# A change to a kernel

A Trainium2 kernel in Tile. Each change is traced through the code before it is run; then its result is given, and at the end why.

## The kernel

This version passes the check below. Parts that the changes do not touch are left out, as marked.

~~~python
from contextlib import ExitStack
import numpy as np
import concourse.bass as bass
import concourse.tile as tile
from concourse import mybir
from concourse._compat import with_exitstack
F32 = mybir.dt.float32
F16 = mybir.dt.float16
F32R = mybir.dt.float32r
BF = mybir.dt.bfloat16
I32 = mybir.dt.int32
AF = mybir.ActivationFunctionType
ALU = mybir.AluOpType
AX = mybir.AxisListType
ENG = mybir.EngineType
PSUM = bass.MemoryType.PSUM
DRAM = bass.MemoryType.DRAM
W = 32
J = 3
EG = 128 * J
SG = 4
B = 8
F = 64
H = 4
D = H * F
C_EA, C_H, XW = 5, 69, 134
CL = 18
CW = 65 + CL
BIG = float(2.0 ** 100)
SLACK = 64
LN_EPS = 1e-5
BN_EPS = 1e-5
SM_EPS = 1e-16
DW = 12
DT_ = 10
DE = 128 * DT_
DENSE = 0.45
LEAD = 6
RING = 24
BUDGET = 1600
def plan(N, E):
    NB = N // 128 + 1
    NG = -(-E // EG)
    lo, hi = [], []
    for g in range(NG):
        nom = (g * EG * N) // E
        lo.append(max(0, min(nom - SLACK, NB * 128 - W)))
        hi.append(max(0, min(nom + SLACK, NB * 128 - W)))
    return NB, NG, lo, hi
def plan1(N, E):
    NB, NG, _, _ = plan(N, E)
    ng = min(NG, -(-int(NG * (1 - DENSE)) // SG) * SG)
    e0 = ng * EG
    nb = max(0, -(-(E - e0) // DE))
    lo, hi = [], []
    for k in range(nb):
        nom = ((e0 + k * DE) * N) // E
        lo.append(max(0, min(nom - SLACK, NB * 128)))
        hi.append(max(0, min(nom + SLACK, NB * 128)))
    return ng, nb, lo, hi
@with_exitstack
def gnn_kernel(ctx, tc, N, E, x_in, src_in, dst_in, dstp_in, dstn_in, base_in, lohi_in, srcd_in, dstd_in, strd_in, strp_in, based_in,
# ... lines 63 to 65 left out
    NB, NG, LO, HI = plan(N, E)
    NG1, ND, DLO, DHI = plan1(N, E)
    NTD = ND * DT_
    NDP = based_in.shape[1]
    NA = max(NB * DW, 128)
    NP = NB * 128
    NT = NG * J
    NGP = base_in.shape[1]
    SP = [ENG.SP]
    const = ctx.enter_context(tc.tile_pool(name="const", bufs=1))
    res = ctx.enter_context(tc.tile_pool(name="res", bufs=1))
    dram = ctx.enter_context(tc.tile_pool(name="dram", bufs=1, space=DRAM))
    first = ExitStack()
    TH = dram.tile([NP, F], F32, name="TH")
    TH1 = dram.tile([NP, F], F32, name="TH1")
    XR = dram.tile([NP, 3, D], BF, name="XR")
    TAB = [dram.tile([NP, H * CW], F32, name=f"TAB{i}") for i in range(2)]
    SAB = [dram.tile([NP, F], F32, name=f"SAB{i}") for i in range(2)]
    SDB = [dram.tile([NP + 128, F], F32, name=f"SDB{i}") for i in range(2)]
    DT = dram.tile([NT, 128], BF, name="DT")
    FT = dram.tile([2, NT, 128], BF, name="FT")
    cst = const.tile([128, 547], F32, name="cst")
# ... lines 88 to 93 left out
    identb = const.tile([128, 128], BF, name="identb")
    nc.vector.tensor_copy(identb[:], ident[:])
    ones = const.tile([128, 128], F32, name="ones")
    nc.vector.memset(ones[:], 1.0)
    onesb = const.tile([96, 128], BF, name="onesb")
    nc.vector.memset(onesb[:], 1.0)
    srcs = res.tile([128, NT], I32, name="srcs")
    nc.sync.dma_start(srcs[:], src_in)
    base_i = res.tile([1, NGP], I32, name="base_i")
    delta = res.tile([128, NG, J], BF, name="delta")
    last = res.tile([128, NG, J], BF, name="last")
    wcat = const.tile([128, D], F32, name="wcat")
    nc.scalar.dma_start(wcat[:], wcat_in)
    wl2 = const.tile([128, 2, F], F32, name="wl2")
    nc.scalar.dma_start(wl2[:], wl2_in)
    wr = const.tile([66, D], F32, name="wr")
    nc.scalar.dma_start(wr[:], wr_in)
    attz = const.tile([128, 2, 47], F32, name="attz")
    nc.scalar.dma_start(attz[:], attz_in)
    w1 = const.tile([128, F], F32, name="w1")
    nc.scalar.dma_start(w1[:], w1_in)
    b1b = const.tile([128, F], F32, name="b1b")
    nc.scalar.dma_start(b1b[:], b1_in.partition_broadcast(128))
    gbb = const.tile([128, 2, F], F32, name="gbb")
    nc.scalar.dma_start(gbb[:], gb_in.partition_broadcast(128))
    tmp = ctx.enter_context(ExitStack())
    tp = tmp.enter_context(tc.tile_pool(name="tmp", bufs=1))
    wec = tp.tile([128, D], F32, name="wec")
    nc.scalar.dma_start(wec[:], wec_in)
    whi = const.tile([128, D], F32R, name="whi")
    nc.vector.tensor_copy(whi[:], wec[:])
    wlo = const.tile([128, D], F32R, name="wlo")
    nc.vector.tensor_tensor(wlo[:], wec[:], whi[:], ALU.subtract)
    boutb = tp.tile([128, 5, F], F32, name="boutb")
    nc.scalar.dma_start(boutb[:], bout_in.partition_broadcast(128))
    browb = tp.tile([128, 2, D], F32, name="browb")
    nc.scalar.dma_start(browb[:], brow_in.partition_broadcast(128))
    bself = tp.tile([128, D], F32, name="bself")
    nc.vector.tensor_tensor(bself[:], browb[:, 0], browb[:, 1], ALU.add)
    def parts(row, n, name):
        p = const.tile([96, n], BF, name=name)
        nc.vector.memset(p[:], 0.0)
        r = tp.tile([1, n], F32, name=name + "_r")
        nc.vector.tensor_copy(r[:], row)
        for q in range(3):
            nc.vector.tensor_copy(p[32 * q:32 * q + 1, :], r[:])
            if q < 2:
                nc.vector.tensor_tensor(r[:], r[:], p[32 * q:32 * q + 1, :], ALU.subtract)
        return p
    bparts = parts(bself[0:1], D, "bparts")
    wself = const.tile([128, D], F32, name="wself")
    nc.vector.tensor_copy(wself[64:128], wcat[64:128])
    nc.vector.tensor_tensor(wself[0:64], wcat[0:64], wr[0:64], ALU.add)
    bout = tp.tile([128, F], F32, name="bout")
# ... lines 148 to 151 left out
    zero = const.tile([128, H * CW], F32, name="zero")
    nc.vector.memset(zero[:], 0.0)
    h0 = res.tile([128, NB, F], F32, name="h0")
    out0 = res.tile([128, NB, F], F32, name="out0")
    rdeg = res.tile([128, NB], F32, name="rdeg")
    h1 = h0
    if ND:
        based_i = res.tile([1, NDP], I32, name="based_i")
        dval = res.tile([128, NTD], F32, name="dval")
        dpos = res.tile([128, NTD], F32, name="dpos")
        dplc = res.tile([DT_ * DW, ND], F32, name="dplc")
    flag = res.tile([1, 2], I32, name="flag")
    def bank(pool, tag, dt=F32):
        n = 512 if dt == F32 else 1024
        return pool.tile([128, n], dt, name=tag, tag=tag)
    halves = {}
    def half():
        if halves.get("of") is not psm:
            halves.update(of=psm, bank=bank(psm, "misc"), n=0)
        halves["n"] += 1
        n = 256 * (halves["n"] % 2)
        return halves["bank"][:, n:n + 256]
    def turn(out_, in_, idn):
        nc.tensor.transpose(out_, in_, idn)
    early = ExitStack()
    psm = early.enter_context(tc.tile_pool(name="psm0", bufs=2, space=PSUM))
    with tc.tile_pool(name="pre", bufs=1) as pre:
        bi = pre.tile([1, NGP], I32, name="bi")
        nc.sync.dma_start(bi[:], base_in)
        lohi = pre.tile([1, 2, NGP], F32, name="lohi")
        nc.sync.dma_start(lohi[:], lohi_in)
        di = pre.tile([128, NT], I32, name="di")
        nc.sync.dma_start(di[:], dst_in)
        bf = pre.tile([1, NGP], F32, name="bf")
# ... lines 186 to 189 left out
        df = pre.tile([128, NG, J], F32, name="df")
# ... lines 191 to 200 left out
        bad = pre.tile([1, 4], F32, name="bad")
        cnt = pre.tile([128, 1], F32, name="cnt")
        ff = pre.tile([128, 2, NT], BF, name="ff")
        dn = pre.tile([128, NT], I32, name="dn")
        nc.sync.dma_start(dn[:], dstp_in)
        dq_ = pre.tile([128, NT], F32, name="dq_")
        nc.vector.tensor_tensor(dq_[:], di[:], dn[:], ALU.subtract)
        nc.vector.tensor_scalar(ff[:, 0], dq_[:], -BIG, None, ALU.mult)
        ok = pre.tile([128, NT], F32, name="ok")
# ... lines 210 to 213 left out
        dn2 = pre.tile([128, NT], I32, name="dn2")
# ... lines 215 to 218 left out
        for c in range(0, NT, 128):
# ... lines 220 to 223 left out
            dts = pre.tile([128, 3, 128], BF, name="dts", bufs=3)
# ... lines 225 to 233 left out
        if NG > 2:
            dd = pre.tile([1, NGP], F32, name="dd")
# ... lines 236 to 239 left out
        if ND:
            def add_bad(v):
                nc.vector.tensor_tensor(bad[:, 0:1], bad[:, 0:1], v, ALU.add)
            def inside(v, n, m, top):
                t = pre.tile([128, m], F32, name="in_t")
                nc.vector.tensor_scalar(t[:n], v, 0.0, None, ALU.is_ge)
                nc.vector.scalar_tensor_tensor(t[:n], v, float(top), t[:n], ALU.is_lt, ALU.mult, accum_out=cnt[:n])
                pc = bank(psm, "misc")
                nc.tensor.matmul(pc[0:1, 0:1], cnt[:n], ones[:n, 0:1], start=True, stop=True)
                nc.vector.tensor_scalar(bad[:, 1:2], pc[0:1, 0:1], float(n * m), None, ALU.is_lt)
                add_bad(bad[:, 1:2])
            bdi = pre.tile([1, NDP], I32, name="bdi")
            nc.sync.dma_start(bdi[:], based_in)
            lhd = pre.tile([1, 2, NDP], F32, name="lhd")
            nc.sync.dma_start(lhd[:], lohid_in)
            bdf = pre.tile([1, NDP], F32, name="bdf")
            nc.vector.tensor_copy(bdf[:], bdi[:])
            nc.vector.tensor_tensor(bdf[:], bdf[:], lhd[:, 0], ALU.max)
            nc.vector.tensor_tensor(bdf[:], bdf[:], lhd[:, 1], ALU.min)
            nc.vector.tensor_copy(based_i[:], bdf[:])
            if ND > 2:
                db2 = pre.tile([1, NDP], F32, name="db2")
                nc.vector.tensor_tensor(db2[:, :ND - 2], bdf[:, 2:ND], bdf[:, :ND - 2], ALU.subtract)
                nc.vector.tensor_scalar(db2[:, :ND - 2], db2[:, :ND - 2], 128.0, None, ALU.is_lt, op1=ALU.add,
                                        accum_out=bad[:, 1:2])
                add_bad(bad[:, 1:2])
            sdi = pre.tile([128, NTD], I32, name="sdi")
            nc.sync.dma_start(sdi[:], srcd_in)
            ddi = pre.tile([128, NTD], I32, name="ddi")
            nc.sync.dma_start(ddi[:], dstd_in)
            tdi = pre.tile([128, NTD], I32, name="tdi")
            nc.sync.dma_start(tdi[:], strd_in.partition_broadcast(128))
            tpi = pre.tile([DT_ * DW, ND], I32, name="tpi")
            nc.sync.dma_start(tpi[:], strp_in)
            q = pre.tile([128, NTD], I32, name="dq")
# ... lines 275 to 278 left out
            d1 = pre.tile([128, NTD], F32, name="d1")
            d2 = pre.tile([128, NTD], F32, name="d2")
            nc.vector.tensor_copy(d1[:], ddi[:])
            nc.vector.tensor_copy(d2[:], tdi[:])
            nc.vector.tensor_tensor(d1[:], d1[:], d2[:], ALU.subtract)
            inside(d1[:], 128, NTD, DW)
            nc.vector.scalar_tensor_tensor(dval[:], dval[:], float(DW), d1[:], ALU.mult, ALU.add)
            pb = bank(psm, "misc")
            nc.tensor.matmul(pb[:DT_ * DW, :ND], ones[0:1, :DT_ * DW], bdf[:, :ND], start=True, stop=True)
            nc.vector.tensor_copy(dplc[:], tpi[:])
            nc.vector.tensor_tensor(dplc[:], dplc[:], pb[:DT_ * DW, :ND], ALU.subtract)
            nc.vector.tensor_scalar(dplc[:], dplc[:], cst[:DT_ * DW, 418:419], None, ALU.add)
            inside(dplc[:], DT_ * DW, ND, 128)
# ... lines 292 to 295 left out
    def norm(wk, xv, hv, nb):
        s = wk.tile([128, nb], F32, name="ln_s")
        nc.vector.tensor_reduce(s[:], xv, AX.X, ALU.add)
        nc.vector.tensor_scalar(s[:], s[:], 1.0 / F, None, ALU.mult)
        xc = wk.tile([128, nb, F], F32, name="ln_xc")
        nc.vector.tensor_tensor(xc[:], xv, s[:].unsqueeze(2).to_broadcast([128, nb, F]), ALU.subtract)
        sq = wk.tile([128, nb, F], F32, name="ln_sq")
        nc.scalar.activation(sq[:], xc[:], AF.Square)
        v = wk.tile([128, nb], F32, name="ln_v")
# ... lines 305 to 310 left out
    CH = 14
    with tc.tile_pool(name="ln", bufs=2) as wk:
        for c in range(0, NB, CH):
            nb = min(CH, NB - c)
            xc = wk.tile([128, CH, F], F32, name="xc", bufs=4)
            nc.sync.dma_start(xc[:, :nb, :], x_in.rearrange("(b p) f -> p b f", p=128)[:, c:c + nb, :])
            hv = h0[:, c:c + nb, :]
            norm(wk, xc[:, :nb, :], hv, nb)
            nc.sync.dma_start(TH.rearrange("(b p) w -> p b w", p=128)[:, c:c + nb, :], hv)
    def bc(ap, n):
        a = [list(q) for q in ap.ap]
        return bass.AP(ap.tensor, ap.offset, [a[0], [0, n]] + a[1:])
    neu = zero[:]
    z64 = zero[:, :64]
    def init0(c, n):
        for i in range(2):
            nc.sync.dma_start(TAB[i].rearrange("(b p) w -> p b w", p=128)[:, c:c + n, :], bc(neu, n))
    def init1(c, n):
        for i in range(2):
            nc.scalar.dma_start(SAB[i].rearrange("(b p) w -> p b w", p=128)[:, c:c + n, :], bc(z64, n))
    early.close()
    ps = first.enter_context(tc.tile_pool(name="ps", bufs=1, space=PSUM))
    psy = first.enter_context(tc.tile_pool(name="psy", bufs=2, space=PSUM))
    psm = first.enter_context(tc.tile_pool(name="psm", bufs=1, space=PSUM))
    hts = [const.tile([66, 128], F32, name=f"hts{i}") for i in range(2)]
    for t in hts:
        nc.vector.memset(t[:], 1.0)
    def xr_block(wk, b):
        yield 0, 0
        pt = half()
        turn(pt[:64, :128], h0[:, b, :], ident[:])
        ht = hts[b % 2]
        nc.scalar.copy(ht[0:64, :], pt[:64, :128])
        yield 335, 2
        px = half()
        nc.tensor.matmul(px[:, :D], ht[:], wr[:], start=True, stop=True)
        xr = wk.tile([128, 3, D], BF, name="xr")
        rr = wk.tile([128, D], F32, name="rr")
        nc.scalar.copy(xr[:, 0, :], px[:, :D])
        nc.vector.tensor_tensor(rr[:], px[:, :D], xr[:, 0, :], ALU.subtract)
        yield 335, 2
        nc.scalar.copy(xr[:, 1, :], rr[:])
        nc.vector.tensor_tensor(xr[:, 2, :], rr[:], xr[:, 1, :], ALU.subtract)
        nc.sync.dma_start(XR[b * 128:(b + 1) * 128], xr[:])
    class Group:
        pass
    def att_load(wk, g, dtb, base):
        s = Group()
        s.g, s.gx, s.base, s.dtb = g, gx[:, g % RING], base, dtb
        s.xrw = wk.tile([96, D], BF, name="xrw", bufs=6)
        nc.sync.dma_start(s.xrw[:], XR[bass.ds(base, W)].rearrange("n q c -> q n c"))
        return s
    def att_hot(wk, pair):
        q, n = pair[0].g % SG, len(pair)
        oh = wk.tile([96, 2 * EG], BF, name="oh", bufs=3)
        nc.vector.tensor_scalar(oh[:, :n * EG], pair[0].dtb[:, q * EG:(q + n) * EG], nrow[:96], None, ALU.is_equal)
        for k, s in enumerate(pair):
            s.oh = oh[:, k * EG:(k + 1) * EG]
    def att_turn_x(wk, s):
        px = bank(ps, "xt")
        for j in range(J):
            turn(px[:, 128 * j:128 * (j + 1)], s.gx[:, j, C_EA:C_EA + 128], ident[:])
        s.xh = wk.tile([128, EG], F32R, name="xh", bufs=3)
        nc.scalar.copy(s.xh[:], px[:, :EG])
        s.xl = wk.tile([128, EG], F32R, name="xl", bufs=3)
        nc.vector.tensor_tensor(s.xl[:], px[:, :EG], s.xh[:], ALU.subtract)
    def att_lin(wk, s):
        py = psy.tile([128, 2, 512], F32, name="y", tag="y")
        for hf in range(2):
            nc.tensor.matmul(py[:, hf, :EG], s.xrw[:, 128 * hf:128 * (hf + 1)], s.oh, start=True, stop=False)
            for k, (w, x) in enumerate(((whi, s.xh), (wlo, s.xh), (whi, s.xl))):
                nc.tensor.matmul(py[:, hf, :EG], w[:, 128 * hf:128 * (hf + 1)], x[:], start=False, stop=(k == 2))
        t = wk.tile([128, 2, EG], F32, name="t", bufs=2)
        nc.scalar.mul(t[:], py[:, :, :EG], 0.2)
        s.lr = wk.tile([128, 2, EG], F32, name="lr", bufs=3)
        nc.vector.tensor_tensor(s.lr[:], py[:, :, :EG], t[:], ALU.max)
    def att_score(pair, S, k, end):
        for hf in range(2):
            for u in range(2):
                c = 32 * (2 * u + hf)
                nc.tensor.matmul(S[c:c + 32, :EG], attz[:, hf, 15 - k:47 - k], pair[min(u, len(pair) - 1)].lr[:, hf, :],
                                 start=(k == 0), stop=end)
    def soft_copy(wk, t):
        t.s = wk.tile([128, EG], F32, name="s", bufs=1)
        nc.scalar.copy(t.s[:], t.S[:, :EG])
    def soft_scan(wk, t):
        t.f = wk.tile([128, EG], F32, name="f", bufs=1)
        nc.vector.tensor_tensor_scan(t.f[:], t.fl[:, 0], t.s[:], -BIG, ALU.add, ALU.max)
        t.m = wk.tile([128, EG], F32, name="m", bufs=1)
        nc.vector.tensor_tensor_scan(t.m[:, ::-1], t.fl[:, 1, ::-1], t.f[:, ::-1], -BIG, ALU.add, ALU.max)
        nc.vector.tensor_tensor(t.s[:], t.s[:], t.m[:], ALU.subtract)
    def soft_turn_m(wk, t):
        pm = bank(ps, "o")
        for j in range(J):
            turn(pm[:, 128 * j:128 * (j + 1)], t.m[:, 128 * j:128 * (j + 1)], ident[:])
        nk = (t.n + 1) // 2
        t.mt = wk.tile([128, J, 2, B // 2, H], F32, name="mt")
        nc.scalar.copy(t.mt.rearrange("p j u k h -> p (j u) h k")[:, :, :, :nk],
                       pm[:, :EG].rearrange("p (c h k) -> p c h k", h=H, k=16)[:, :, :, :nk])
    def soft_max_out(t):
        for u in range(min(2, t.n)):
            nk = (t.n - u + 1) // 2
            g = t.g0 + u
            for j in range(J):
                nc.vector.tensor_tensor(
                    gx[:, g % RING:g % RING + 2 * nk - 1:2, j, 0:H], t.mt[:, j, u, :nk],
                    last[:, g:g + 2 * nk - 1:2, j].unsqueeze(2).to_broadcast([128, nk, H]), ALU.mult)
    def soft_exp(wk, t):
        nc.scalar.activation(t.f[:], t.s[:], AF.Exp)
    def soft_turn_e(wk, t):
        pe = bank(ps, "o")
        for j in range(J):
            turn(pe[:, 128 * j:128 * (j + 1)], t.f[:, 128 * j:128 * (j + 1)], ident[:])
        nk = (t.n + 1) // 2
        t.et = wk.tile([128, B // 2, J * 2 * H], F32, name="et")
        nc.scalar.copy(t.et[:, :nk].rearrange("p k c -> p c k"),
                       pe[:, :EG].rearrange("p (c k) -> p c k", k=16)[:, :, :nk])
    def att_weigh(wk, t, k):
        g, n = t.g0 + 2 * k, min(2, t.n - 2 * k)
        a = Group()
        a.g, a.n = g, n
        a.s0 = wk.tile([128, J, 2, W], F32, name="s0")
# ... lines 433 to 437 left out
        a.wg = wk.tile([128, J * 2, H, W], F32, name="wg", bufs=2)
# ... lines 439 to 442 left out
    def att_sum(wk, a, sts):
        po = bank(ps, "o")
        for u in range(a.n):
            x = gx[:, (a.g + u) % RING]
            for j in range(J):
                for h in range(H):
                    nc.tensor.matmul(po[32 * h:32 * h + W, CW * u + 65:CW * (u + 1)], a.s0[:, j, u],
                                     x[:, j, CL * h:CL * (h + 1)], start=(j == 0), stop=(j == J - 1))
            for j in range(J):
                nc.tensor.matmul(po[:, CW * u:CW * u + 65], a.wg[:, 2 * j + u].rearrange("p h n -> p (h n)"),
                                 x[:, j, C_H:XW], start=(j == 0), stop=(j == J - 1))
        o = wk.tile([128, 2, CW], F32, name="o", bufs=4)
        nc.scalar.copy(o[:, :a.n].rearrange("p u c -> p (u c)"), po[:, :CW * a.n])
        for u in range(a.n):
            g = a.g + u
            nc.sync.dma_start(TAB[g % 2][bass.ds(sts[g].base, W)].rearrange("n (h c) -> h n c", h=H), o[:, u])
    def att_node(wk, hb, tabs, ob, rdb):
        yield 0, 4
        G = wk.tile([128, 2, H, CW], F32, name="G", bufs=4)
        for i in range(2):
            nc.sync.dma_start(G[:, i].rearrange("p h c -> p (h c)"), tabs[i])
        yield 450, 4
        ls = wk.tile([128, H * CL], F32, name="ls")
        hx = wk.tile([128, 128], F32, name="hx", bufs=3)
        nc.vector.tensor_tensor(ls.rearrange("p (h c) -> p h c", h=H), G[:, 0, :, 65:CW], G[:, 1, :, 65:CW], ALU.add)
        nc.vector.tensor_scalar(rdb, ls[:, 4:5], 1.0, None, ALU.max)
        nc.vector.reciprocal(rdb, rdb)
        nc.vector.tensor_scalar(hx[:, 64:128], ls[:, C_EA:C_H], rdb, None, ALU.mult)
        nc.scalar.copy(hx[:, 0:64], hb)
        yield 0, 2
        pt = half()
        turn(pt[:, :128], hx[:], ident[:])
        hxt = wk.tile([128, 128], F32, name="hxt")
        nc.scalar.copy(hxt[:], pt[:, :128])
        yield 335, 2
        py = half()
        for hf in range(2):
            c = slice(128 * hf, 128 * (hf + 1))
            nc.tensor.matmul(py[:, c], bparts[:, c], onesb[:], start=True, stop=False)
            nc.tensor.matmul(py[:, c], wself[:, c], hxt[:], start=False, stop=True)
        t = wk.tile([128, D], F32, name="yt")
        nc.scalar.mul(t[:], py[:, :D], 0.2)
        nc.vector.tensor_tensor(t[:], py[:, :D], t[:], ALU.max)
        yield 300, 2
        pn = half()
        for hf in range(2):
            nc.tensor.matmul(pn[:, 2 * hf:2 * hf + 2], t[:, 128 * hf:128 * (hf + 1)], attz[:, hf, 15:47:16],
                             start=True, stop=True)
        w = wk.tile([128, 3, H], F32, name="w", bufs=3)
        nc.vector.tensor_scalar(w[:, 0:2], G[:, :, :, 64], 0.5, -BIG, ALU.is_lt, ALU.mult)
        nc.vector.tensor_tensor(w[:, 0:2], w[:, 0:2], G[:, :, 0, 65:69], ALU.add)
        nc.vector.tensor_copy(w[:, 2], pn[:, 0:H])
        nm = wk.tile([128, H], F32, name="nm")
        nc.vector.tensor_reduce(nm[:], w.rearrange("p i h -> p h i"), AX.X, ALU.max)
        nc.vector.tensor_tensor(w[:], w[:], nm[:].unsqueeze(1).to_broadcast([128, 3, H]), ALU.subtract)
        yield 420, 2
        nc.scalar.activation(w[:], w[:], AF.Exp)
        wd = wk.tile([128, 2, H], F32, name="wd")
        nc.vector.tensor_tensor(wd[:], w[:, 0:2], G[:, :, :, 64], ALU.mult)
        dn = wk.tile([128, H], F32, name="dn")
# ... lines 503 to 507 left out
        yield 335, 2
        a = wk.tile([128, D], F32, name="a", bufs=2)
        for h in range(H):
            nc.scalar.mul(a[:, F * h:F * (h + 1)], hx[:, 0:64], w[:, 2, h:h + 1])
        for i in range(2):
            gw = wk.tile([128, H, F], F32, name="gw")
# ... lines 514 to 516 left out
            if i == 0:
                yield 335, 1
        yield 0, 2
# ... lines 520 to 522 left out
        at = wk.tile([128, 2, 128], F32, name="at")
        nc.scalar.copy(at.rearrange("p i n -> p (i n)"), pa[:, :256])
        yield 0, 2
        po = half()
        nc.tensor.matmul(po[:, :F], onesb[:], boutp[:], start=True, stop=False)
        for i in range(2):
            nc.tensor.matmul(po[:, :F], at[:, i, :], wl2[:, i, :], start=False, stop=(i == 1))
        nc.scalar.copy(ob, po[:, :F])
    with tc.tile_pool(name="wk", bufs=2) as wk:
        xr_at, fin_at, ini_at = {}, {}, {}
        CI = 7
        NR = (NG + 1) // 2
        for b in range(NB):
            g = next((g for g in range(NG) if HI[g] + W > 128 * b), NG - 1)
            xr_at.setdefault(max(-1, g // 2 - 7), []).append(b)
            g = next((g for g in range(NG) if LO[g] >= 128 * (b + 1)), NG)
            fin_at.setdefault(min(NG - 1, g) // 2, []).append(b)
        for c in range(0, NB, CI):
            g = next((g for g in range(NG) if HI[g] + W > 128 * c), NG - 1)
            ini_at.setdefault(max(-1, g // 2 - 4), []).append((c, min(CI, NB - c)))
        dtbs, st, steps = {}, {}, []
        gx = wk.tile([128, RING, J, XW], F32, name="gx", bufs=1)
        nc.vector.memset(gx[:, :, :, 4:5], 1.0)
        nc.vector.memset(gx[:, :, :, XW - 1:XW], 1.0)
        fls = [wk.tile([128, 2, EG], BF, name=f"fl{k}", bufs=1) for k in range(2)]
        for t in fls:
            nc.vector.memset(t[:], 0.0)
        def pair(r):
            return [g for g in (2 * r, 2 * r + 1) if g < NG]
        def fetch(r):
            if r < NR:
                g, n = 2 * r, len(pair(r))
                nc.sync.dma_start(gx[:, g % RING:g % RING + n, :, C_EA:C_H],
                                  ea_in[g * EG:(g + n) * EG].rearrange("(u j p) f -> p u j f", j=J, p=128))
            for g in pair(r):
                if g % SG == 0:
                    n = min(SG, NG - g)
                    dtb = dtbs[g // SG] = wk.tile([96, SG * EG], BF, name="dtb", bufs=3)
                    nc.sync.dma_start(dtb[:, :n * EG],
                                      DT[g * J:(g + n) * J].rearrange("t p -> (t p)").partition_broadcast(96))
                x = gx[:, g % RING]
                for j in range(J):
                    t = g * J + j
                    nc.gpsimd.indirect_dma_start(out=x[:, j, C_H:XW - 1], out_offset=None, in_=TH[:],
                                                 in_offset=bass.IndirectOffsetOnAxis(ap=srcs[:, t:t + 1], axis=0))
        def load(r):
            for g in pair(r):
                for b in range((HI[g] + W - 1) // 128 + 1):
                    finish(("xr", b))
                base = nc.values_load(base_i[0:1, g:g + 1], engines=SP, min_val=LO[g], max_val=HI[g],
                                      skip_runtime_bounds_check_because="clamped to these bounds on the chip")
                st[g] = att_load(wk, g, dtbs[g // SG], base)
        def open_batch(g0):
            t = Group()
            t.g0, t.n = g0, min(B, NG - g0)
            t.fl = fls[g0 // B % 2]
            for u in range(min(2, t.n)):
                nk = (t.n - u + 1) // 2
                for h in range(H):
                    c = 64 * u + 16 * h
                    nc.sync.dma_start(t.fl[c:c + nk], FT[:, g0 * J:(g0 + t.n) * J].rearrange("q (g j) p -> g q (j p)", j=J)[u:t.n:2])
            t.S = bank(ps, "S")
            return t
        credit = [0]
        turn_no = [0]
        def step(budget=BUDGET // 2):
            credit[0] = min(credit[0] + budget, 2 * budget)
            turn_no[0] += 1
            for k in list(steps):
                (c, at), gen, _ = k
                if c <= max(credit[0], 0) and at <= turn_no[0]:
                    credit[0] -= c
                    v = next(gen, None)
                    if v is None:
                        steps.remove(k)
                    else:
                        k[0] = v[0], turn_no[0] + v[1]
        def finish(what):
            for k in [k for k in steps if k[2] == what]:
                for _ in k[1]:
                    pass
                steps.remove(k)
        for r in range(LEAD // 2):
            fetch(r)
        for c, n in ini_at[-1]:
            init0(c, n)
        for b in xr_at[-1]:
            for _ in xr_block(wk, b):
                pass
        for r in range(min(2, NR)):
# ... lines 613 to 617 left out
        with tc.manual_schedule(engines={ENG.PE, ENG.Activation, ENG.DVE}):
            i = 0
            while i <= NR or soft or todo or wait or done:
                for c, n in ini_at.get(i, []):
                    init0(c, n)
                for b in xr_at.get(i, []):
                    steps.append([(0, 0), xr_block(wk, b), ("xr", b)])
# ... lines 625 to 632 left out
                if 1 <= i <= NR:
# ... lines 634 to 637 left out
                    if p[-1] == bat.g0 + bat.n - 1:
                        soft.append([0, bat])
                for k in soft:
                    if k[0] == 1:
# ... lines 642 to 644 left out
                if todo:
                    wait.append(att_weigh(wk, *todo.pop(0)))
                step()
                if len(now) > 1:
# ... lines 649 to 662 left out
                if done:
# ... lines 664 to 667 left out
                    for b in fin_at.get(a.g // 2, []):
                        sl = slice(128 * b, 128 * (b + 1))
                        steps.append([(0, 0), att_node(wk, h0[:, b, :], [TAB[k][sl] for k in range(2)], out0[:, b, :], rdeg[:, b:b + 1]),
                                      ("node", b)])
# ... lines 672 to 675 left out
                i += 1
        while steps:
            step(10 ** 9)
    first.close()
    psm = ctx.enter_context(tc.tile_pool(name="psm2", bufs=2, space=PSUM))
    def same(wk, dst):
        df = wk.tile([128, 1], F32, name="v_df")
        nc.vector.tensor_copy(df[:], dst)
        dw = wk.tile([128, 128], F32, name="v_dw")
# ... lines 685 to 687 left out
        eq = wk.tile([128, 128], F32, name="v_eq")
        nc.vector.tensor_scalar(eq[:], pt[:, :128], df[:], None, ALU.is_equal)
        tr = wk.tile([128, 128], F32, name="v_tr")
        nc.vector.tensor_tensor(tr[:], eq[:], lowtri, ALU.mult)
        rk = wk.tile([128, 1], F32, name="v_rk")
# ... lines 693 to 695 left out
        ri = wk.tile([128, 1], I32, name="v_ri")
        nc.vector.tensor_copy(ri[:], rk[:])
        return eq, ri
    def gather(out, table, idx):
        nc.gpsimd.indirect_dma_start(out=out, out_offset=None, in_=table[:],
                                     in_offset=bass.IndirectOffsetOnAxis(ap=idx, axis=0))
    def scatter(table, idx, src):
        nc.gpsimd.indirect_dma_start(out=table[:], out_offset=bass.IndirectOffsetOnAxis(ap=idx, axis=0),
                                     in_=src, in_offset=None, bounds_check=NP - 1, oob_is_err=False)
    def indices(wk, g):
        ix = wk.tile([128, 2, J], I32, name="v_ix")
        nc.sync.dma_start(ix[:, 0, :], src_in.rearrange("p (g j) -> p g j", j=J)[:, bass.ds(g, 1), :])
        nc.sync.dma_start(ix[:, 1, :], dst_in.rearrange("p (g j) -> p g j", j=J)[:, bass.ds(g, 1), :])
        return ix
    def rows(t, b):
        return t.rearrange("(b p) w -> b p w", p=128)[bass.ds(b, 1)].rearrange("b p w -> (b p) w")
    def slow_att_tile(wk, g, j, ix, ea, attb):
        src, dst = ix[:, 0, j:j + 1], ix[:, 1, j:j + 1]
        eq, ri = same(wk, dst)
        hs = wk.tile([128, 2 * F], F32, name="v_hs")
        gather(hs[:, 0:F], TH, src)
        nc.vector.tensor_copy(hs[:, F:2 * F], ea[:, j, :])
        hd = wk.tile([128, F], F32, name="v_hd")
        gather(hd[:], TH, dst)
        st = wk.tile([128, H, CW], F32, name="v_st")
        gather(st.rearrange("p h c -> p (h c)"), TAB[0], dst)
        pt = bank(psm, "misc")
        turn(pt[:, 0:128], hs[:], ident[:])
        turn(pt[:64, 128:256], hd[:], ident[:])
        xt = wk.tile([128, 128], F32, name="v_xt")
        nc.vector.tensor_copy(xt[:], pt[:, 0:128])
        ht = wk.tile([66, 128], F32, name="v_ht")
        nc.vector.memset(ht[:], 1.0)
        nc.vector.tensor_copy(ht[0:64, :], pt[:64, 128:256])
        py = bank(psm, "misc")
        nc.tensor.matmul(py[:, :D], xt[:], wcat[:], start=True, stop=False)
        nc.tensor.matmul(py[:, :D], ht[:], wr[:], start=False, stop=True)
        t = wk.tile([128, D], F32, name="v_t")
        nc.scalar.mul(t[:], py[:, :D], 0.2)
        nc.vector.tensor_tensor(t[:], py[:, :D], t[:], ALU.max)
        nc.vector.tensor_tensor(t[:], t[:], attb[:], ALU.mult)
        al = wk.tile([128, H], F32, name="v_al")
        nc.vector.tensor_reduce(al[:], t.rearrange("p (h f) -> p h f", h=H), AX.X, ALU.add)
        mk = wk.tile([128, 128], F32, name="v_mk")
        nc.vector.tensor_scalar(mk[:], eq[:], BIG, -BIG, ALU.mult, ALU.add)
        nm = wk.tile([128, H], F32, name="v_nm")
        for h in range(H):
            aw = wk.tile([128, 128], F32, name="v_aw")
# ... lines 744 to 746 left out
            nc.vector.tensor_tensor(aw[:], pa[:, :128], mk[:], ALU.add)
            nc.vector.tensor_reduce(nm[:, h:h + 1], aw[:], AX.X, ALU.max)
        om = wk.tile([128, H], F32, name="v_om")
        nc.vector.tensor_scalar(om[:], st[:, :, 64], 0.5, -BIG, ALU.is_lt, ALU.mult)
        nc.vector.tensor_tensor(om[:], om[:], st[:, 0, 65:69], ALU.add)
        nc.vector.tensor_tensor(nm[:], nm[:], om[:], ALU.max)
        wo = wk.tile([128, 2, H], F32, name="v_wo")
        nc.vector.tensor_tensor(wo[:, 0, :], om[:], nm[:], ALU.subtract)
        nc.vector.tensor_tensor(wo[:, 1, :], al[:], nm[:], ALU.subtract)
        nc.scalar.activation(wo[:], wo[:], AF.Exp)
        r = wk.tile([128, H, 65], F32, name="v_r")
# ... lines 758 to 767 left out
        e1 = wk.tile([128, H * CL], F32, name="v_e1")
# ... lines 769 to 780 left out
    with tc.tile_pool(name="slow", bufs=1) as wk:
        attb = wk.tile([128, D], F32, name="attb")
# ... lines 783 to 786 left out
        with tc.For_i(0, n_g, 1) as g:
            ix = indices(wk, g)
            ea = wk.tile([128, J, F], F32, name="v_ea")
# ... lines 790 to 793 left out
        with tc.For_i(0, n_b, 1) as b:
            hb = wk.tile([128, F], F32, name="v_hb")
            nc.vector.tensor_copy(hb[:].unsqueeze(1), h0[:, bass.ds(b, 1), :])
            ob = wk.tile([128, F], F32, name="v_ob")
            rb = wk.tile([128, 1], F32, name="v_rb")
# ... lines 799 to 802 left out
    late = ctx.enter_context(tc.tile_pool(name="late", bufs=1))
    xs = late.tile([128, NB, F], F32, name="xs")
# ... lines 805 to 809 left out
    iota16 = late.tile([128, NA], F16, name="iota16")
    with tc.tile_pool(name="io", bufs=1) as io:
        iof = io.tile([128, NA], F32, name="iof")
        nc.sync.dma_start(iof[:], iota_in.partition_broadcast(128))
        nc.vector.tensor_copy(iota16[:], iof[:])
    with tc.tile_pool(name="mid", bufs=1) as wk:
        nc.vector.tensor_scalar(out0[:, NB - 1, :], out0[:, NB - 1, :], nmask, None, ALU.mult)
        s = wk.tile([128, F], F32, name="bn_s")
# ... lines 818 to 820 left out
        mu = wk.tile([128, F], F32, name="mu")
# ... lines 822 to 824 left out
        v = wk.tile([128, F], F32, name="bn_v")
        sq = wk.tile([128, NB, F], F32, name="bn_sq")
# ... lines 827 to 830 left out
        sd = wk.tile([128, F], F32, name="sd")
# ... lines 832 to 835 left out
        with tc.tile_pool(name="midc", bufs=2) as wc:
# ... lines 837 to 850 left out
    psa = ctx.enter_context(tc.tile_pool(name="psa", bufs=5, space=PSUM))
    psd = ctx.enter_context(tc.tile_pool(name="psd", bufs=1, space=PSUM))
    def sage_group(wk, g, gy, base):
        q = g % SG
        s0 = wk.tile([128, J, W], F16, name="s1")
# ... lines 856 to 862 left out
        o = wk.tile([32, F], F32, name="o1", bufs=4)
        nc.scalar.copy(o[:], po[0:32, 0:64])
        nc.sync.dma_start(SAB[g % 2][bass.ds(base, W)], o[:])
    AC = -(-NB // 3)
    assert AC * DW <= 512
    def dense_tile(wk, t, at, k):
        ohp = wk.tile([128, 128], F16, name="ohp", bufs=3)
        nc.vector.tensor_scalar(ohp[:], iota16[:, 0:128], dpos[:, t:t + 1], None, ALU.is_equal)
        oha = wk.tile([128, NA], F16, name="oha", bufs=3)
# ... lines 872 to 881 left out
    def dense_sum(wk, k, at, base):
        M = DT_ * DW
# ... lines 884 to 889 left out
        ds = wk.tile([M, 128], F32, name="ds")
        nc.scalar.copy(ds[:], pd[:M, :128])
        pl = wk.tile([M, 128], F32, name="pl")
# ... lines 893 to 896 left out
        o = wk.tile([128, F], F32, name="od")
        nc.scalar.copy(o[:], po[:, :F])
        nc.sync.dma_start(SDB[k % 2][bass.ds(base, 128)], o[:])
    def sage_node(wk, hb, xb, rdb, sabs, ob):
        n = len(sabs)
        S = wk.tile([128, 4, F], F32, name="S")
# ... lines 903 to 906 left out
        hx = wk.tile([128, 128], F32, name="hx1")
# ... lines 908 to 911 left out
        hxt = wk.tile([128, 128], F32, name="hxt1")
# ... lines 913 to 915 left out
        o = wk.tile([128, F], F32, name="of")
# ... lines 917 to 919 left out
    def touched(b):
        g = [g for g in range(NG1) if LO[g] < 128 * (b + 1) and HI[g] + W > 128 * b]
        k = [k for k in range(ND) if DLO[k] < 128 * (b + 1) and DHI[k] + 128 > 128 * b]
        return (SAB if g else []) + (SDB if k else []), max(g, default=-1), max(k, default=-1)
    with tc.tile_pool(name="wk1", bufs=2) as wk:
        per = NTD / max(1, NG1)
        gys, at = {}, None
        t = k = 0
        sums = []
        def fetch1(c):
            g = c * SG
            n = min(SG, NG1 - g)
            gy = gys[c] = wk.tile([128, SG, J, 2, F], F16, name="gy", bufs=4)
            g32 = gy.bitcast(F32)
            for q in range(n):
                for j in range(J):
                    i = (g + q) * J + j
                    nc.gpsimd.indirect_dma_start(
                        out=g32[:, q, j].rearrange("p t w -> p (t w)"), out_offset=None, in_=TH1[:],
                        in_offset=bass.IndirectOffsetOnAxis(ap=srcs[:, i:i + 1], axis=0))
        def step():
            if sums and next(sums[0], 1):
                sums.pop(0)
# ... lines 943 to 947 left out
        def init(tabs, which, top):
            end = NB + which
            for b in range(min(end, top)):
                if b not in inited[which]:
                    n = min(7, end - b)
                    for i in range(2):
                        nc.scalar.dma_start(tabs[i].rearrange("(b p) w -> p b w", p=128)[:, b:b + n, :], bc(z64, n))
                    inited[which].update(range(b, b + n))
        if ND:
            inited[1].update(range(DLO[0] // 128))
        for g in range(NG1 + 1):
# ... lines 959 to 965 left out
            while t < (NTD if g >= NG1 - 1 else min(NTD, int(per * (g + 1)))):
                if t % DT_ == 0:
                    at = wk.tile([128, NB, DT_ * DW], F16, name="at")
# ... lines 969 to 989 left out
    with tc.tile_pool(name="slow1", bufs=1) as wk:
        with tc.For_i(0, n_b, 1) as b:
            nc.sync.dma_start(rows(SAB[0], b), z64)
        with tc.For_i(0, n_g, 1) as g:
            ix = indices(wk, g)
            for j in range(J):
                eq, ri = same(wk, ix[:, 1, j:j + 1])
                eh = wk.tile([128, 128], F16, name="v_eh")
                nc.vector.tensor_copy(eh[:], eq[:])
                hs = wk.tile([128, 2, F], F16, name="v_h1")
                gather(hs.bitcast(F32).rearrange("p t w -> p (t w)"), TH1, ix[:, 0, j:j + 1])
                st = wk.tile([128, F], F32, name="v_s1")
# ... lines 1002 to 1007 left out
        with tc.For_i(0, n_b, 1) as b:
            hb = wk.tile([128, F], F32, name="v_hb1")
            nc.vector.tensor_copy(hb[:].unsqueeze(1), h1[:, bass.ds(b, 1), :])
            xb = wk.tile([128, F], F32, name="v_xb1")
            nc.vector.tensor_copy(xb[:].unsqueeze(1), xs[:, bass.ds(b, 1), :])
            rb = wk.tile([128, 1], F32, name="v_rb1")
            nc.vector.tensor_copy(rb[:], rdeg[:, bass.ds(b, 1)])
            sage_node(wk, hb[:], xb[:], rb[:], [rows(SAB[0], b)], rows(out, b))
_INS = ["x", "src", "dst", "edge_attr_64", "L0_gnn_W_l", "L0_gnn_b_l", "L0_gnn_W_r", "L0_gnn_b_r", "L0_gnn_W_e",
        "L0_gnn_att", "L0_gnn_bias", "L0_gnn_gamma", "L0_gnn_beta", "L1_gnn_w_l", "L1_gnn_w_r", "L1_gnn_b"]
def layout(inputs):
    a = {k: np.ascontiguousarray(inputs[k]) for k in _INS}
    N, E = a["x"].shape[0], a["src"].shape[0]
    NB, NG, LO, HI = plan(N, E)
    NP, EP, NGP = NB * 128, NG * EG, -(-NG // SG) * SG
# ... lines 1023 to 1055 left out
    NDP = max(1, ND)
# ... lines 1057 to 1091 left out
def kernel(**inputs):
# ... lines 1093 to 1099 left out
    for name, a in lay.items():
        arrays[f"in_{name}_dram"] = a
        args.append(nc.dram_tensor(f"in_{name}_dram", a.shape, _mybir.dt.from_np(a.dtype), kind="ExternalInput").ap())
    args.append(nc.dram_tensor("out_0_dram", (NP, F), F32, kind="ExternalOutput").ap())
# ... lines 1104 to 1108 left out
~~~

## The check

Each version is built for the chip and then run in the instruction-level simulator with its race detector on. The run must end, and the outputs must be finite and agree with the reference within bounds. A version can fail by a data race, a semaphore race, a deadlock, NaN or inf, wrong values, a read of memory that it has not written, or a refusal by the build. The simulator fills memory that was never written with NaN and refuses most reads of bytes that still belong to an earlier tile. Tile gives a tile its slot at its first write; tiles of one tag take their slots in the order in which the code first writes them, while other ready work may be reordered; a deadlock over slots is found when the kernel is built. The race detector takes semaphore waits and drains, with what follows from them, as order. Queue order serves between TensorE's matmuls and transposes, except in the row-tile case below; on another engine it does not order a compute instruction's write after an earlier compute instruction's read, whatever the distance. It also counts as data races, when nothing orders them, two engines on one PSUM bank and 32-partition quadrant, reads included; two matmuls from different row tiles of one tiling mode into one bank and quadrant; and two Pool instructions in which different Q7 cores both read or both write the same 16 partitions, the cores being counted from each operand's start partition. A wait on an engine's compute instruction covers its earlier compute instructions. Most reads of SBUF or PSUM bytes last written under another tensor's name are refused, padding included.

## Change 1, to the kernel above

~~~diff
--- before.py
+++ after.py
@@ -336,19 +336,20 @@
     for t in hts:
         nc.vector.memset(t[:], 1.0)
     def xr_block(wk, b):
-        yield 0, 0
+        yield 0, 0, 1
         pt = half()
         turn(pt[:64, :128], h0[:, b, :], ident[:])
         ht = hts[b % 2]
         nc.scalar.copy(ht[0:64, :], pt[:64, :128])
-        yield 335, 2
+        yield 335, 2, 1
         px = half()
         nc.tensor.matmul(px[:, :D], ht[:], wr[:], start=True, stop=True)
         xr = wk.tile([128, 3, D], BF, name="xr")
         rr = wk.tile([128, D], F32, name="rr")
+        nc.scalar.copy(rr[:], px[:, :D])
         nc.scalar.copy(xr[:, 0, :], px[:, :D])
-        nc.vector.tensor_tensor(rr[:], px[:, :D], xr[:, 0, :], ALU.subtract)
-        yield 335, 2
+        nc.vector.tensor_tensor(rr[:], rr[:], xr[:, 0, :], ALU.subtract)
+        yield 335, 2, 0
         nc.scalar.copy(xr[:, 1, :], rr[:])
         nc.vector.tensor_tensor(xr[:, 2, :], rr[:], xr[:, 1, :], ALU.subtract)
         nc.sync.dma_start(XR[b * 128:(b + 1) * 128], xr[:])
@@ -457,11 +458,11 @@
             g = a.g + u
             nc.sync.dma_start(TAB[g % 2][bass.ds(sts[g].base, W)].rearrange("n (h c) -> h n c", h=H), o[:, u])
     def att_node(wk, hb, tabs, ob, rdb):
-        yield 0, 4
+        yield 0, 4, 0
         G = wk.tile([128, 2, H, CW], F32, name="G", bufs=4)
         for i in range(2):
             nc.sync.dma_start(G[:, i].rearrange("p h c -> p (h c)"), tabs[i])
-        yield 450, 4
+        yield 450, 4, 0
         ls = wk.tile([128, H * CL], F32, name="ls")
         hx = wk.tile([128, 128], F32, name="hx", bufs=3)
         nc.vector.tensor_tensor(ls.rearrange("p (h c) -> p h c", h=H), G[:, 0, :, 65:CW], G[:, 1, :, 65:CW], ALU.add)
@@ -469,33 +470,35 @@
         nc.vector.reciprocal(rdb, rdb)
         nc.vector.tensor_scalar(hx[:, 64:128], ls[:, C_EA:C_H], rdb, None, ALU.mult)
         nc.scalar.copy(hx[:, 0:64], hb)
-        yield 0, 2
+        yield 0, 2, 1
         pt = half()
         turn(pt[:, :128], hx[:], ident[:])
         hxt = wk.tile([128, 128], F32, name="hxt")
         nc.scalar.copy(hxt[:], pt[:, :128])
-        yield 335, 2
+        yield 335, 2, 1
         py = half()
         for hf in range(2):
             c = slice(128 * hf, 128 * (hf + 1))
             nc.tensor.matmul(py[:, c], bparts[:, c], onesb[:], start=True, stop=False)
             nc.tensor.matmul(py[:, c], wself[:, c], hxt[:], start=False, stop=True)
         t = wk.tile([128, D], F32, name="yt")
+        y = wk.tile([128, D], F32, name="ys", bufs=1)
         nc.scalar.mul(t[:], py[:, :D], 0.2)
-        nc.vector.tensor_tensor(t[:], py[:, :D], t[:], ALU.max)
-        yield 300, 2
+        nc.scalar.copy(y[:], py[:, :D])
+        nc.vector.tensor_tensor(t[:], y[:], t[:], ALU.max)
+        yield 300, 2, 1
         pn = half()
         for hf in range(2):
             nc.tensor.matmul(pn[:, 2 * hf:2 * hf + 2], t[:, 128 * hf:128 * (hf + 1)], attz[:, hf, 15:47:16],
                              start=True, stop=True)
         w = wk.tile([128, 3, H], F32, name="w", bufs=3)
+        nc.scalar.copy(w[:, 2], pn[:, 0:H])
         nc.vector.tensor_scalar(w[:, 0:2], G[:, :, :, 64], 0.5, -BIG, ALU.is_lt, ALU.mult)
         nc.vector.tensor_tensor(w[:, 0:2], w[:, 0:2], G[:, :, 0, 65:69], ALU.add)
-        nc.vector.tensor_copy(w[:, 2], pn[:, 0:H])
         nm = wk.tile([128, H], F32, name="nm")
         nc.vector.tensor_reduce(nm[:], w.rearrange("p i h -> p h i"), AX.X, ALU.max)
         nc.vector.tensor_tensor(w[:], w[:], nm[:].unsqueeze(1).to_broadcast([128, 3, H]), ALU.subtract)
-        yield 420, 2
+        yield 420, 2, 0
         nc.scalar.activation(w[:], w[:], AF.Exp)
         wd = wk.tile([128, 2, H], F32, name="wd")
         nc.vector.tensor_tensor(wd[:], w[:, 0:2], G[:, :, :, 64], ALU.mult)
@@ -505,7 +508,7 @@
         nc.vector.reciprocal(dn[:], dn[:])
         nc.vector.scalar_tensor_tensor(w[:], w[:], 1.0 / H, dn[:].unsqueeze(1).to_broadcast([128, 3, H]), ALU.mult,
                                        ALU.mult)
-        yield 335, 2
+        yield 335, 2, 0
         a = wk.tile([128, D], F32, name="a", bufs=2)
         for h in range(H):
             nc.scalar.mul(a[:, F * h:F * (h + 1)], hx[:, 0:64], w[:, 2, h:h + 1])
@@ -515,14 +518,14 @@
                 nc.scalar.mul(gw[:, h], G[:, i, h, 0:64], w[:, i, h:h + 1])
             nc.vector.tensor_tensor(a[:], a[:], gw.rearrange("p h f -> p (h f)"), ALU.add)
             if i == 0:
-                yield 335, 1
-        yield 0, 2
+                yield 335, 1, 0
+        yield 0, 2, 1
         pa = half()
         for i in range(2):
             turn(pa[:, 128 * i:128 * (i + 1)], a[:, 128 * i:128 * (i + 1)], ident[:])
-        at = wk.tile([128, 2, 128], F32, name="at")
+        at = wk.tile([128, 2, 128], F32, name="at", bufs=1)
         nc.scalar.copy(at.rearrange("p i n -> p (i n)"), pa[:, :256])
-        yield 0, 2
+        yield 0, 2, 1
         po = half()
         nc.tensor.matmul(po[:, :F], onesb[:], boutp[:], start=True, stop=False)
         for i in range(2):
@@ -585,18 +588,21 @@
             return t
         credit = [0]
         turn_no = [0]
+        turn_no = [0]
         def step(budget=BUDGET // 2):
             credit[0] = min(credit[0] + budget, 2 * budget)
             turn_no[0] += 1
+            pe = 0
             for k in list(steps):
-                (c, at), gen, _ = k
-                if c <= max(credit[0], 0) and at <= turn_no[0]:
+                (c, at, p), gen, _ = k
+                if c <= max(credit[0], 0) and at <= turn_no[0] and (pe + p <= 2 or budget > 10 ** 6):
                     credit[0] -= c
+                    pe += p
                     v = next(gen, None)
                     if v is None:
                         steps.remove(k)
                     else:
-                        k[0] = v[0], turn_no[0] + v[1]
+                        k[0] = v[0], turn_no[0] + v[1], v[2]
         def finish(what):
             for k in [k for k in steps if k[2] == what]:
                 for _ in k[1]:
@@ -621,7 +627,7 @@
                 for c, n in ini_at.get(i, []):
                     init0(c, n)
                 for b in xr_at.get(i, []):
-                    steps.append([(0, 0), xr_block(wk, b), ("xr", b)])
+                    steps.append([(0, 0, 0), xr_block(wk, b), ("xr", b)])
                 fetch(i + LEAD // 2)
                 if i + 2 < NR:
                     load(i + 2)
@@ -667,7 +673,7 @@
                         del st[g]
                     for b in fin_at.get(a.g // 2, []):
                         sl = slice(128 * b, 128 * (b + 1))
-                        steps.append([(0, 0), att_node(wk, h0[:, b, :], [TAB[k][sl] for k in range(2)], out0[:, b, :], rdeg[:, b:b + 1]),
+                        steps.append([(0, 0, 0), att_node(wk, h0[:, b, :], [TAB[k][sl] for k in range(2)], out0[:, b, :], rdeg[:, b:b + 1]),
                                       ("node", b)])
                 done, wait = done + wait, []
                 if i + 2 < NR:
~~~

### Trace

1. Hunks in order.
- Hunk 1, `xr_block`: yields gain a third field. `rr` is first filled by a ScalarE copy of `px` (PSUM bank "misc"); the VectorE subtract now reads `rr` and `xr[:, 0]` in SBUF.
- Hunk 2, `att_node` head: third field only.
- Hunk 3: new tile `y` (tag "ys", [128, 256] F32, `bufs=1`, pool `wk`), filled by ScalarE from `py`; the max reads `y`; the copy of `pn` into `w[:, 2]` moves to ScalarE.
- Hunk 4: third field only.
- Hunk 5: `at` goes from 2 slots to `bufs=1`; third fields.
- Hunk 6, `step`: second `turn_no = [0]`; a cap `pe + p <= 2` per call.
- Hunks 7 and 8: initial states become `(0, 0, 0)`.

2. Tuple shapes. `(c, at, p), gen, _ = k` needs triples. Both appends give triples, every yield in the diff gives three values, and `k[0] = v[0], turn_no[0] + v[1], v[2]` rebuilds a triple. `finish` uses only `k[1]` and `k[2]`. The second `turn_no = [0]` rebinds before any call. The slow path (lines 799 to 802) is left out. With `p` at most 1 the cap admits two PSUM stages per call, and `step(10 ** 9)` lifts it, so `while steps:` ends.

3. `xr_block` values. `rr = px`, `xr0 = bf16(px)`, `rr = rr - xr0`: the same residual as before, given an fp32 to fp32 copy. ScalarE reads PSUM and writes SBUF, which the Trainium skill, "PSUM — Partial Sum Buffer", allows. The in-place `tensor_tensor` has two SBUF inputs, both from partition 0. `rr` is written whole under its own name before its first read; Tile orders ScalarE write, VectorE read and write, ScalarE read.

4. `y` and `w`. `t = max(y, 0.2·py)` with `y = py`: unchanged. `y` is written and read inside one stage, with no yield between `nc.scalar.copy(y[:], ...)` and `nc.vector.tensor_tensor(t[:], y[:], t[:], ALU.max)`. Node B's write into the single slot needs only node A's max, traced earlier on VectorE and depending on earlier ScalarE instructions. No cycle forms here. `w[:, 2]` (columns 8 to 11) now comes from ScalarE, columns 0 to 7 from VectorE; all twelve are written before `tensor_reduce(nm[:], ...)`.

5. The "misc" bank. `half()` returns columns 256:512 and 0:256 in turn, of one tile in `psm` (`bufs=1`). Each stage takes its half, writes and reads it before its next yield, so a changed order of stages cannot overwrite a half with a pending reader in trace order. The printed readers are now all ScalarE, and TensorE against ScalarE on one tile's bank is serialised by Tile. The groups in `py` run `start=True`, then `stop=True`, for hf = 0 before hf = 1 starts; the second start clears bits, and the finished data stays.

6. Space. `ys` adds 256·4 = 1024 B per partition. `at` was 2 slots of 2·128·4 = 1024 B and is now one, freeing 1024 B. Net change in `wk` is 0.

7. `at` with one slot: does its life cross a yield? It is written in stage 7, `nc.scalar.copy(at.rearrange("p i n -> p (i n)"), pa[:, :256])`, then `yield 0, 2, 1`, then read in stage 8 by `nc.tensor.matmul(po[:, :F], at[:, i, :], wl2[:, i, :], ...)`. It does cross. The slot is released only after those matmuls. Other generators may be traced for at least two calls of `step` in between.

8. What follows if node B's stage 7 is traced between A's stage 7 and A's stage 8?
- TensorE order: A7 turns, B7 turns into `pa`, A8 matmuls into `po`.
- ScalarE order: A7 copy, B7 copy, A8 `nc.scalar.copy(ob, po[:, :F])`.
- B7's copy needs the slot, so it needs A8's matmuls.
- A8's matmuls write the same "misc" bank that B7's copy reads, and are traced after it, so the bank ordering makes them follow B7's copy.
That is a cycle of dependences, independent of queue order: copy needs slot, slot needs matmul, matmul needs copy. With two slots B7 took the second slot and the cycle stayed open; a third node in the window was needed.

9. Does that interleaving occur? Take two nodes appended together, as when `fin_at.get(a.g // 2, [])` holds several blocks. `fin_at.setdefault(min(NG - 1, g) // 2, [])` collects in the last key every block for which no `LO[g] >= 128 * (b + 1)`. `LO` is capped at `NB * 128 - W`, so b = NB−1 never qualifies. For b = NB−2 the need is `LO[g] >= 128 * (NB - 1)`. Since `NB = N // 128 + 1`, `N < 128 * NB`, and `LO[NG-1]` is about `N - 64` less one group's node span `EG * N / E`. So NB−2 also lands in the last key unless `N mod 128` exceeds 64 plus that span. N and E come from `setup_inputs`, which is left out. The plan's `SLACK = 64` with `W = 32` gives the rule only, so the count is two blocks for somewhat more than half of the residues, and more when the residue is small relative to the span, never fewer than one.

10. Run two such nodes, A and B, in the final `while steps: step(10 ** 9)`. Credit is near 10⁹, the cap is off, so only `at <= turn_no[0]` gates. Both start at turn T.
- T: initial `yield 0, 4, 0`. T+4: load of `G`. T+8: `hx`. T+10: `hxt`. T+12: `t`. T+14: `w`. T+16: Exp. T+18: `a`, i = 0. T+19: i = 1.
- T+21: A7, then B7 in the same call, since `list(steps)` is walked in order.
- T+23: A8, then B8.
Slots held across yields for two nodes: `G` 4, `hx` 3, `hxt` 2, `yt` 2, `w` 3, `a` 2, all enough. `at` has 1 for two live tiles. The order A7, B7, A8 of step 8 is traced exactly. Leaving `manual_schedule` does not help, as the cycle runs through the slot and the bank.

11. Middle trips. Nodes normally start several rounds apart, but credit and the new cap delay stages. Stages 7 and 8 cost 0 and have `p = 1`. If B reaches stage 7 within one turn after A's stage 7, or A8 is held by the cap, the same order appears. A is earlier in `steps`, so at equal turns A8 precedes B7. The number of `step` calls per round lies in lines left out, so this case is possible and not shown.

12. Other tiles under the cap. `hts[b % 2]` lives across one yield; blocks b and b+2 would clash if three `xr_block` generators overlap. Walk order is by age and both stages have `p = 1`, so the older block is offered the turn first; only the cost 335 of its matmul stage can hold it while b+2's cost-0 stage runs. Three blocks in one window needs `xr_at` keys close together, which depends on N and E. Such a clash gives wrong values at run time, later than any build finding.

13. Weighing. Operands, values and space close in steps 3 to 6. The single slot of `at` crosses a yield, and any two nodes in step close a cycle through the slot and the "misc" bank. The tail of `fin_at` probably supplies such a pair, and the middle may as well; both depend on N and E. A slot deadlock is found at build, ahead of any simulated fault such as step 12. A pass needs every node's stage 8 traced before the next node's stage 7. The forecast is a deadlock reported by the build.

Verdict before the run: it deadlocks (chance of passing: 30 in 100).

### Result

The version deadlocked.

~~~text
DeadlockException: Deadlock detected!
Tile at_40679 (needed by I-40680, InstTensorCopy from kernel.py::527) is waiting for a slot of tag 'at' (without tag= or offset=, a tile's tag is its name) of pool 'wk' (bufs=1); all of that tag's slots are held by at_40675.
If the tiles on a line above must be live at the same time, raise bufs= for their tag or give some of them another tag.
  line 1110, in kernel: with _tile.TileContext(nc) as tc:
~~~

## Trying a fix

Steps 7, 8 and 10 found this: at_40675 is node A's tile, and at_40679, needed by I-40680 at kernel.py::527, is the next node's. `bufs=1` set it off. The second slot is to return; folding `ys` into `yt` frees its 1024 B.

~~~diff
--- before.py
+++ after.py
@@ -483,8 +483,6 @@
             nc.tensor.matmul(py[:, c], wself[:, c], hxt[:], start=False, stop=True)
         t = wk.tile([128, D], F32, name="yt")
-        y = wk.tile([128, D], F32, name="ys", bufs=1)
-        nc.scalar.mul(t[:], py[:, :D], 0.2)
-        nc.scalar.copy(y[:], py[:, :D])
-        nc.vector.tensor_tensor(t[:], y[:], t[:], ALU.max)
+        nc.scalar.copy(t[:], py[:, :D])
+        nc.vector.scalar_tensor_tensor(t[:], t[:], 0.2, t[:], ALU.mult, ALU.max)
         yield 300, 2, 1
         pn = half()
@@ -524,5 +522,5 @@
         for i in range(2):
             turn(pa[:, 128 * i:128 * (i + 1)], a[:, 128 * i:128 * (i + 1)], ident[:])
-        at = wk.tile([128, 2, 128], F32, name="at", bufs=1)
+        at = wk.tile([128, 2, 128], F32, name="at")
         nc.scalar.copy(at.rearrange("p i n -> p (i n)"), pa[:, :256])
         yield 0, 2, 1
~~~

Two nodes in step now hold one `at` slot each. The VectorE operation forms max(0.2·t, t) in place from SBUF, so ScalarE stays the only printed reader of these halves. Space returns to the passing kernel's total: 1024 B more for `at`, 1024 B less for `ys`. The remaining risk is the cap, which may bunch three nodes and exhaust `at`, `a`, `hxt` or `yt`, a second deadlock that the first would hide. A pass is more likely. Chance of passing: 75 in 100.

The patched version passed the check.

The run shows no deadlock at these N and E once the second `at` slot is back and `ys` is gone; the patched version was not run on a chip. The patch cures the fault. It gives up the single slot of `at` and moves the factor 0.2 in that stage from ScalarE to VectorE. "Space returns" is wrong: the failing version already had that total. Neither hunk was run alone. `hts[b % 2]` remains, as before the change, a place where three overlapping `xr_block` generators could clash at other N and E.

## Why change 1 failed

The rule that decides the case is in the message: a tile waits for a slot of its tag until the holder is released. Before the change `at` took `bufs=2` from the pool `wk`, so a second node could write its tile while the first one's still waited for its matmuls. The patched version has that protection again. Three nodes in the gap would still exhaust it, and the cap in `step` does not exclude that for other N and E.

On a chip. The build stops while the instructions are being ordered, so no program exists and nothing reaches a chip.

The trace in hindsight. Steps 7 and 8 decided it, and step 10's turns recount correctly. Step 9 is false in "lands in the last key unless `N mod 128` exceeds 64 plus that span": a block first qualified by g = NG−1 (or NG−2 for even NG) gets the same key, `(NG - 1) // 2`, so a shared last key is more common than counted. Step 11 is false in "or A8 is held by the cap, the same order appears": `pe` only grows within a call and B7 comes later in `steps` with the same `p = 1`, so a call that holds A8 by the cap holds B7 too, and the next call offers A8 first. Steps 9 and 11 rested on N, E and loop lines that are left out. The result settles that the overlap occurs, but not whether in the tail or the middle. Step 12 is false in "only the cost 335 of its matmul stage can hold it": the two-turn delay of `yield 335, 2, 1` holds that stage as well, so block b+2 can write `ht` in the gap with credit to spare. The `hts[b % 2]` lines stand unchanged in the patched version, which showed no wrong values.

To carry over. When `bufs` of a tag is cut in a generator that is interleaved with copies of itself, check whether the tile lives across a `yield`, and whether more instances than there are slots can reach their first write before the oldest one's readers are traced. It deadlocks if those readers must also follow the waiting write, as here through the bank that `half()` shares.
